# A change to a kernel

A Trainium2 kernel in raw Bass. Each change is traced through the code before it is run; then its result is given, and at the end why.

## The inputs

From the reference program:

~~~python
kernel_name = 'mk_seq_preln_d1_jaxref_r8_e559d8'
~~~

The reference program's inputs, by name, type and shape:

~~~text
L0_attn_x: float32 [4, 512, 256]
L0_attn_Wq: float32 [256, 256]
L0_attn_Wk: float32 [64, 256]
L0_attn_Wv: float32 [64, 256]
L0_attn_Wo: float32 [256, 256]
L0_ffn_gate_w: float32 [32, 256]
L0_ffn_w_gate_up: float32 [32, 256, 352]
L0_ffn_w_down: float32 [32, 176, 256]
L0_ffn_ws_gate_up: float32 [256, 704]
L0_ffn_ws_down: float32 [352, 256]
~~~

## The kernel

This version passes the check below. Parts that the changes do not touch are left out, as marked.

~~~python
from contextlib import ExitStack
import concourse.bass as bass
from concourse import mybir
F32 = mybir.dt.float32
BF16 = mybir.dt.bfloat16
U32 = mybir.dt.uint32
ALU = mybir.AluOpType
ACT = mybir.ActivationFunctionType
AX = mybir.AxisListType
P = 128
NB, S, H = 4, 512, 256
T = NB * S
NT = S // P
HK = H // P
NH, NKV = 16, 4
HD = H // NH
REP = NH // NKV
E, I, TOPK, C = 32, 176, 6, 48
G, TG = 8, 3
EG = E // G
ISH = 2 * I
SCALE_W = 16.0
EPS = 1e-5
ATT_SCALE = float(HD) ** -0.5
PAIRS = E // 2
SIDE = (1, 3, 5, 7, 9, 11)
CHAINS = [[j for j in range(PAIRS) if j not in SIDE], list(SIDE)]
CH = NB * NT // 2
SIDE_POOL = 5
MAIN = [(SIDE_POOL + n) % CH for n in range(CH)]
NY = 4
AHEAD = 8
ROWS = T + P
XW = H + E
MROW = 96
KR = 99
QPART = (0, 0, 1, 1, 0, 2)
KPART = (0, 1, 0, 1, 2, 0)
STEPS = NB * NKV
UNITS = STEPS * 16
LAG = 24
AVLAG = LAG + 6
NP = 3
NA, NS = 3, 2
END = UNITS + 78
PRE = [(10, "T0", 1), (11, "T1", 1), (14, "Q0", 2), (19, "Q1", 2), (24, "KV", 2), (27, "VT", 1)]
POST = [(31, "OT0", 1), (32, "OT1", 1), (35, "W0", 2), (38, "W1", 2), (48, "U0", 1), (49, "U1", 1),
        (51, "GL", 1), (52, "A0", 2), (54, "A1", 2), (56, "GT", 1), (57, "A2", 2), (59, "A3", 2),
        (62, "A4", 2), (64, "A5", 2), (68, "D0", 3), (71, "D1", 3), (76, "ST", 1)]
LAST = [(31, "OT0", 1), (32, "OT1", 1), (33, "W0", 1), (34, "W1", 1), (48, "U0", 1), (49, "U1", 1),
        (51, "GL", 1), (53, "GT", 1), (54, "A0", 2), (56, "A1", 2), (60, "A2", 2), (62, "A3", 2),
        (64, "ST", 1), (65, "A4", 2), (67, "A5", 2), (69, "D0", 3), (72, "D1", 1), (73, "KP", 1)]
PROLOGUE = ["T0", "T1", "Q0", "Q1", "KV", "VT"]
STACK_OUT, STACK_IN = 39, (44, 54)
FREE_EARLY = 64 * (NB - 2) + 48
FREE_ALL = UNITS + AVLAG + 2
NORM1, NORM2 = 0, 38
NSTATS, NAGGR, NAPPLY = (0, 1, 3, 4), 5, 7
def table():
    out = [(16 * (s + 1) + 2, "MT", s, 1) for s in range(STEPS)]
    out += [(16 * s + AVLAG + 15, "NT", s, 1) for s in range(STEPS)]
    out += [(64 * (b - 1) + u, n, b, w) for b in range(1, NB) for u, n, w in PRE]
    out += [(64 * (b + 1) + u, n, b, w) for b in range(NB - 1) for u, n, w in POST]
    out += [(64 * NB + u, n, NB - 1, w) for u, n, w in LAST]
    return sorted(out)
TABLE = table()
for (t0, n0, _, w0), (t1, n1, _, _) in zip(TABLE, TABLE[1:]):
    assert t0 + w0 <= t1, (t0, n0, w0, t1, n1)
ORDER = [(n, 0) for n in PROLOGUE] + [(n, b) for _, n, b, _ in TABLE]
PLACE = {p: n for n, p in enumerate(ORDER)}
def parts_at(t):
    return [((n, b), t - u, w) for u, n, b, w in TABLE if u <= t < u + w]
def products_at(t):
    return [(n, b) for u, n, b, w in TABLE if u + w - 1 == t]
def norms_at(t):
    out = [(0, t // 64 + 1)] if t % 64 == NORM1 and 0 <= t and t // 64 + 1 < NB else []
    return out + ([(1, t // 64 - 1)] if t % 64 == NORM2 and t >= 64 and t // 64 - 1 < NB else [])
NORMS = [(0, 0)] + [n for t in range(END) for n in norms_at(t)]
NORM_AT = {n: i + 1 for i, n in enumerate(NORMS)}
def moe_kernel(nc, x, wq, wkv, wo, gate, wsgu, wsd, wgu, wd, cosr, sinr, ident_in, keys_in, tri_in,
               emask_in, pad_in, out):
    x_scr = nc.dram_tensor("x_scr", [ROWS, XW], F32).ap()
    plane = nc.dram_tensor("plane", [4 * ROWS, H], F32).ap()
    q_scr = nc.dram_tensor("q_scr", [2, 3, H, S], BF16).ap()
    k_scr = nc.dram_tensor("k_scr", [2, 3, NKV * HD, S], BF16).ap()
    with ExitStack() as ctx:
        def sb(name, shape, dt=F32):
            return ctx.enter_context(nc.sbuf_tensor(name, shape, dt))
        def sem(name):
            return ctx.enter_context(nc.semaphore(name))
        ps_a = ctx.enter_context(nc.psum_tensor("ps_a", [P, 1, S], F32))
        ps_a2 = ctx.enter_context(nc.psum_tensor("ps_a2", [P, 1, S], F32))
        ps_a3 = ctx.enter_context(nc.psum_tensor("ps_a3", [P, 1, S], F32))
        ps_s = ctx.enter_context(nc.psum_tensor("ps_s", [P, NS, S], F32))
        ps_o = ctx.enter_context(nc.psum_tensor("ps_o", [P, 1, S], F32))
        ps_m = ctx.enter_context(nc.psum_tensor("ps_m", [P, 2, S], F32))
        score = [ps_a, ps_a2, ps_a3]
        xs = sb("xs", [P, NB * NT, H])
        wq_s, wkv_s = sb("wq_s", [P, HK, H]), sb("wkv_s", [P, HK, P])
        wo_s, gate_s = sb("wo_s", [P, HK, H]), sb("gate_s", [P, HK, E])
        wsgu_s, wsd_s = sb("wsgu_s", [P, HK, 2 * ISH]), sb("wsd_s", [P, 3, H])
        cos_s, sin_s = sb("cos_s", [P, S]), sb("sin_s", [P, S])
# ... lines 103 to 107 left out
        qa = early[:, 2 * NT * H:2 * NT * H + 3 * S].rearrange("p (c s) -> p c s", c=3)
        qb = early[:, 2 * NT * H + 3 * S:2 * NT * H + 6 * S].rearrange("p (c s) -> p c s", c=3)
        part = early[:, 2 * NT * H + 6 * S:].bitcast(BF16).rearrange("p (j c s) -> p j c s", j=3, c=3)
# ... lines 111 to 113 left out
        hs = late[:, NT * XW + HK * S:NT * XW + HK * S + 3 * S].rearrange("p (c s) -> p c s", c=3)
        th = late[:, NT * XW + HK * S + 3 * S:]
        vt, vs = sb("vt", [P, S]), sb("vs", [P, 2, NT, NKV, 2 * HD])
# ... lines 117 to 120 left out
        rstd, halfs = sb("rstd", [P, 2, NT]), sb("halfs", [P, NT])
# ... lines 122 to 126 left out
        cand, best = sb("cand", [P, C + P]), sb("best", [P, C])
        merged, best2 = sb("merged", [E, 4 * C]), sb("best2", [E, 64])
        idf, idz, idx = sb("idf", [P, 16]), sb("idz", [P, 16]), sb("idx", [P, 2, 16], U32)
        wslot, wtmp = sb("wslot", [P, PAIRS]), sb("wtmp", [P, PAIRS, E])
        zero = sb("zero", [P, XW])
        QSB, KSB, PTB = 2 * NH * S // 2, 2 * NKV * S // 2, NP * REP * S
        big = sb("big", [P, QSB + KSB + PTB])
        qs = big[:, 0:QSB].bitcast(BF16).rearrange("p (b h s) -> p b h s", b=2, h=NH)
        ks = big[:, QSB:QSB + KSB].bitcast(BF16).rearrange("p (b h s) -> p b h s", b=2, h=NKV)
        pt = big[:, QSB + KSB:].rearrange("p (n h s) -> p n h s", n=NP, h=REP)
        EWG, EWD = HK * 2 * I, 2 * H
        NOWN = 6
        NEARLY = 5
        NRING = 7
        ew = [sb(f"ew{n}", [P, EWG + EWD]) for n in range(NOWN)]
# ... lines 142 to 155 left out
        FREE = big[:, (NRING - 4) * (EWG + EWD):(NRING - 4) * (EWG + EWD) + 16 * H]
        fin = [t[:, 4 * H * n:4 * H * n + 4 * H].rearrange("p (a i o) -> p a i o", a=2, i=2)
               for t in (late, FREE) for n in range(CH // 2)]
        assert at0 <= QSB + KSB + PTB, (at0, QSB + KSB + PTB)
        d_x = [sem(f"d_x{b}") for b in range(NB)]
        d_c0, d_c1 = sem("d_c0"), sem("d_c1")
        d_wqkv, d_wsh = sem("d_wqkv"), sem("d_wsh")
        d_ew = [sem(f"d_ew{n}") for n in range(NOWN + NEARLY + NRING)]
        d_part = [sem("d_part0"), sem("d_part1")]
        d_stack = [sem("d_stack0"), sem("d_stack1")]
        d_mrow = [sem("d_mrow0"), sem("d_mrow1")]
        d_scr, d_zero, d_merge = sem("d_scr"), sem("d_zero"), sem("d_merge")
        d_gather, d_plane = [sem(f"d_gather{j}") for j in range(PAIRS)], [sem("d_plane0"), sem("d_plane1")]
        d_fin, d_out = [sem(f"d_fin{n}") for n in range(CH)], sem("d_out")
        s_const, s_dve, s_pool = sem("s_const"), sem("s_dve"), sem("s_pool")
        s_p1, s_max = sem("s_p1"), sem("s_max")
        s_p2, s_exp = sem("s_p2"), sem("s_exp")
        s_av, s_out = sem("s_av"), sem("s_out")
        m_full = [sem("m_full0"), sem("m_full1")]
        m_taken = [sem("m_taken0"), sem("m_taken1")]
        s_stat, s_var, s_rstd, s_xn = sem("s_stat"), sem("s_var"), sem("s_rstd"), sem("s_xn")
        s_roped, s_hi, s_res, s_mid, s_lo = ([sem(f"s_{n}{c}") for c in range(3)]
                                             for n in ("roped", "hi", "res", "mid", "lo"))
        s_mrow, s_tanh, s_keys = sem("s_mrow"), sem("s_tanh"), sem("s_keys")
# ... lines 180 to 184 left out
        RING = [(e % (NOWN + NEARLY + NRING), e // (NOWN + NEARLY + NRING)) for e in range(E)]
        def bank(p):
            return ps_m[:, PLACE[p] % 2, :]
        def wait_bank(eng, p):
            n = PLACE[p]
            if n >= 2:
                eng.wait_ge(m_taken[n % 2], n // 2)
        def wait_product(eng, p):
            eng.wait_ge(m_full[PLACE[p] % 2], PLACE[p] // 2 + 1)
        def full(p):
            return m_full[PLACE[p] % 2]
        def taken(p):
            return m_taken[PLACE[p] % 2]
        def wait_taken(eng, p):
            eng.wait_ge(m_taken[PLACE[p] % 2], PLACE[p] // 2 + 1)
        def wait_added(eng, j):
            c = int(j in SIDE)
            eng.wait_ge(d_plane[c], 16 * (CHAINS[c].index(j) + 1))
        def wait_side(eng, m):
            if m < SIDE_POOL:
                eng.wait_ge(s_side, m + 1)
            else:
                eng.wait_ge(s_fin, m - SIDE_POOL + 1)
        block = ctx.enter_context(nc.Block())
        @block.sync
        def _(sp):
            for b in range(NB):
                sp.dma_start(xs[:, NT * b:NT * b + NT, :],
                             x[S * b:S * b + S, :].rearrange("(i p) h -> p i h", p=P)).then_inc(d_x[b], 16)
                if b == 0:
                    sp.dma_start(ident[:, :], ident_in).then_inc(d_c0, 16)
                    sp.dma_start(wq_s[:, :, :], wq.rearrange("(k p) o -> p k o", p=P)).then_inc(d_wqkv, 16)
                    sp.dma_start(wkv_s[:, :, :], wkv.rearrange("(k p) o -> p k o", p=P)).then_inc(d_wqkv, 16)
                    sp.dma_start(cos_s[:, :], cosr).then_inc(d_c0, 16)
                    sp.dma_start(sin_s[:, :], sinr).then_inc(d_c0, 16)
            def stack_out(b):
                q = b % 2
                for c in range(3):
                    sp.wait_ge(s_lo[c], b + 1)
                if b >= 2:
                    sp.wait_ge(d_stack[q], 16 * 12 * (b // 2))
                for j in range(3):
                    for m in range(2):
                        sp.dma_start(q_scr[q, j, P * m:P * m + P, :], part[:, j, m, :]).then_inc(d_part[q], 16)
                    sp.dma_start(k_scr[q, j, :, :], part[0:NKV * HD, j, 2, :]).then_inc(d_part[q], 16)
            def stack_in(b, blocks):
                q = b % 2
                sp.wait_ge(d_part[q], 16 * 9 * (b // 2 + 1))
                if b >= 2:
                    sp.wait_ge(s_p2, 64 * (b - 1))
                for r in blocks:
                    sp.dma_start(qs[16 * r:16 * r + 16, q, :, :],
                                 q_scr[q, QPART[r]].rearrange("(h d) s -> d h s", d=HD)).then_inc(d_stack[q], 16)
                    sp.dma_start(ks[16 * r:16 * r + 16, q, :, :],
                                 k_scr[q, KPART[r]].rearrange("(h d) s -> d h s", d=HD)).then_inc(d_stack[q], 16)
            def weights(e):
                n, turn = RING[e]
                if turn >= 1:
                    sp.wait_ge(e_dn, (e - (NOWN + NEARLY + NRING)) // 2 + 1)
                t = ew[n]
                sp.dma_start(t[:, 0:EWG].rearrange("p (k f) -> p k f", k=HK),
                             wgu[e].rearrange("(k p) f -> p k f", p=P)).then_inc(d_ew[n], 16)
                sp.dma_start(t[:, EWG:EWG + H], wd[e, 0:P, :]).then_inc(d_ew[n], 16)
                sp.dma_start(t[0:I - P, EWG + H:EWG + EWD], wd[e, P:I, :]).then_inc(d_ew[n], 16)
            sp.wait_ge(s_const, 1)
            stack_out(0)
            stack_in(0, range(6))
            sp.dma_start(wo_s[:, :, :], wo.rearrange("(k p) o -> p k o", p=P)).then_inc(d_c1, 16)
            sp.dma_start(gate_s[:, :, :], gate.rearrange("(k p) o -> p k o", p=P)).then_inc(d_c1, 16)
            sp.dma_start(keys[:, :, :], keys_in).then_inc(d_c1, 16)
            sp.dma_start(tri[:, :, :], tri_in).then_inc(d_c1, 16)
            sp.dma_start(emask[:, :, :], emask_in).then_inc(d_c1, 16)
            sp.dma_start(pad[:, :], pad_in).then_inc(d_c1, 16)
            sp.dma_start(wsgu_s[:, :, :], wsgu.rearrange("(k p) o -> p k o", p=P)).then_inc(d_wsh, 16)
            sp.dma_start(wsd_s[:, 0:2, :], wsd[0:2 * P, :].rearrange("(k p) o -> p k o", p=P)).then_inc(d_wsh, 16)
            sp.dma_start(wsd_s[0:ISH - 2 * P, 2, :], wsd[2 * P:ISH, :]).then_inc(d_wsh, 16)
            sp.dma_start(x_scr[T:ROWS, :], zero[:, :]).then_inc(d_scr, 16)
            for t in range(END + 1):
                for name, b in products_at(t - 1):
# ... lines 264 to 272 left out
                    if name == "ST":
# ... lines 274 to 276 left out
                        if b == NB - 1:
                            sp.wait_ge(s_best, NB)
                            for i in range(NT):
                                sp.dma_start(merged[:, C * i:C * i + C],
# ... lines 281 to 287 left out
                if t % 8 == 3 and t // 8 < ROWS // P:
                    n = 4 * (t // 8)
                    sp.dma_start(plane[P * n:P * n + 4 * P, :].rearrange("(i p) h -> p i h", p=P),
                                 zero[:, None, 0:H].broadcast_to([P, 4, H])).then_inc(d_zero, 16)
                if t == FREE_EARLY + 4:
                    sp.wait_ge(s_pad0, 1)
# ... lines 294 to 301 left out
            for c in (1, 0):
                wait_added(sp, CHAINS[c][-1])
                for n in range(CH):
# ... lines 305 to 307 left out
                    for half in range(2):
                        row = (2 * c + half) * ROWS + 2 * P * m
                        sp.dma_start(fin[m][:, half, :, :],
                                     plane[row:row + 2 * P, :].rearrange("(i p) h -> p i h", p=P)).then_inc(d_fin[m], 16)
            sp.wait_ge(d_out, 16 * NB * 2)
        @block.tensor
        def _(pe):
            def product(p, part=0, parts=1):
# ... lines 316 to 320 left out
                        pe.wait_ge(d_c0, 16 * 3)
                    pe.wait_ge(s_xn, NORM_AT[0, b])
                    wait_bank(pe, p)
                    for i in range(NT):
                        mm = pe.transpose(bank(p)[:, P * i:P * i + P], xn[:, i, P * k:P * k + P], ident[:, :])
                elif name in ("Q0", "Q1", "KV"):
                    if name == "Q0" and first:
                        if b == 0:
                            pe.wait_ge(d_wqkv, 32)
                        wait_taken(pe, ("T0", b))
                        wait_taken(pe, ("T1", b))
                    w = wkv_s[:, :, :] if name == "KV" else wq_s[:, :, P * int(name[1]):P * int(name[1]) + P]
                    if first:
# ... lines 334 to 336 left out
                elif name == "VT":
                    wait_taken(pe, ("KV", b))
                    wait_bank(pe, p)
                    for i in range(NT):
# ... lines 341 to 351 left out
                elif name in ("OT0", "OT1"):
                    k = int(name[2])
                    wait_taken(pe, ("NT", NKV * b + NKV - 1))
                    wait_bank(pe, p)
                    for i in range(NT):
# ... lines 357 to 419 left out
            for name in PROLOGUE:
                product((name, 0))
            for t in range(END):
                if t < UNITS:
                    s, hl, i = t // 16, t // 4 % 4, t % 4
                    b, g = s // NKV, s % NKV
                    if s % NKV == 0 and t % 16 == 0:
                        pe.wait_ge(d_stack[b % 2], 16 * 12 * (b // 2 + 1))
                    if t >= NA:
                        pe.wait_ge(s_max, t - NA + 1)
                    pe.matmul(score[t % NA][:, 0, :], qs[0:MROW, b % 2, REP * g + hl, P * i:P * i + P],
                              ks[0:MROW, b % 2, g, :], start=True, stop=True).then_inc(s_p1, 1)
                v = t - LAG
                if 0 <= v < UNITS:
                    s, kt, hl = v // 16, v // 4 % 4, v % 4
                    b, g = s // NKV, s % NKV
                    if v % 16 == 0:
                        pe.wait_ge(d_mrow[s % 2], 16 * 3 * (s // 2 + 1))
                    if v >= NS:
                        pe.wait_ge(s_exp, v - NS + 1)
                    pe.matmul(ps_s[:, v % NS, :], ks[0:KR, b % 2, g, P * kt:P * kt + P],
                              qs[0:KR, b % 2, REP * g + hl, :], start=True, stop=True).then_inc(s_p2, 1)
                if 0 <= t - AVLAG < UNITS and (t - AVLAG) % 4 == 0:
                    n = (t - AVLAG) // 4
# ... lines 444 to 447 left out
                    if kt == 0 and s % NKV == 0:
                        wait_taken(pe, ("VT", s // NKV))
                    for hl in range(REP):
                        mm = pe.matmul(ps_o[32 * hl:32 * hl + 32, 0, :], vs[:, s // NKV % 2, kt, s % NKV, :],
# ... lines 452 to 455 left out
            def x_turn(j):
                pe.wait_ge(d_gather[j], 16)
                if j >= 2:
                    pe.wait_ge(e_xtc, j - 1)
                for k in range(HK):
                    mm = pe.transpose(score[j % 2][:, 0, P * k:P * k + P], xg[:, j, P * k:P * k + P], ident[:, :])
                mm.then_inc(e_xt, 1)
# ... lines 463 to 477 left out
            def act_turn(j):
                pe.wait_ge(e_act, j + 1)
                if j >= 1:
                    pe.wait_ge(e_atc, j)
                pe.transpose(ps_o[:, 0, 0:P], egu[:, 2 + j % 2, 0:P], ident[:, :])
                pe.transpose(ps_o[0:I - P, 0, P:2 * P], egu[:, 2 + j % 2, P:I], ident[:, :]).then_inc(e_at, 1)
            def down(j):
                pe.wait_ge(e_atc, j + 1)
                if j >= 2:
                    pe.wait_ge(e_y, j - 1)
                for k in range(2):
                    for half in range(2):
                        w = ew[RING[2 * j + half][0]]
                        mm = pe.matmul(ps_m[64 * half:64 * half + 64, j % 2, 0:H],
                                       eat[:, j % 2, k, 64 * half:64 * half + 64],
                                       w[:, EWG + H * k:EWG + H * k + H],
                                       start=(k == 0), stop=(k == 1), skip_group_check=True)
                mm.then_inc(e_dn, 1)
# ... lines 496 to 507 left out
        def _(act):
            def consume(p):
                name, b = p
                if name in ("T0", "T1", "U0", "U1"):
                    dst = (xt if name[0] == "T" else xrt)[:, int(name[1]), :]
                    wait_product(act, p)
                    if name == "T0" and b > 0:
                        wait_product(act, ("KV", b - 1))
                    if name == "U0" and b > 0:
                        wait_product(act, ("A5", b - 1))
                    nc.scalar.activation(dst, bank(p), ACT.Copy).then_inc(taken(p), 1)
                if name in ("OT0", "OT1"):
                    wait_product(act, p)
                    if name == "OT0" and b > 0:
                        wait_product(act, ("W1", b - 1))
                    nc.scalar.activation(ot[:, int(name[2]), :], bank(p), ACT.Copy).then_inc(taken(p), 1)
                if name == "KV":
                    wait_product(act, p)
                    act.wait_ge(s_keys, b + 1)
                    if b > 0:
                        wait_product(act, ("VT", b - 1))
                    nc.scalar.activation(vt[64:P, :], bank(p)[64:P, :], ACT.Copy).then_inc(taken(p), 1)
                if name == "VT":
                    wait_product(act, p)
                    if b >= 2:
                        act.wait_ge(s_av, 16 * (b - 1))
                    nc.scalar.activation(vs[:, b % 2, :, :, 0:HD],
                                         bank(p)[:, 0:NT * NKV * HD].rearrange("p (i g d) -> p i g d", i=NT, g=NKV),
                                         ACT.Copy).then_inc(taken(p), 1)
                if name == "GL":
                    wait_product(act, p)
                    nc.scalar.activation(lgt[:, :], bank(p)[:, 0:P], ACT.Copy).then_inc(taken(p), 1)
                if name in ("A1", "A3", "A5"):
                    c = int(name[1]) // 2
                    g = (f"A{2 * c}", b)
                    m = min(P, ISH - P * c)
                    wait_product(act, g)
                    if (c, b) != (0, 0):
                        wait_taken(act, (f"A{2 * c - 1}", b) if c else ("A5", b - 1))
                    nc.scalar.activation(th[0:m, :], bank(g)[0:m, :], ACT.Tanh, scale=0.5).then_inc(s_tanh, 1)
            def apply(kind, b, half):
                if half == 0:
                    act.wait_ge(s_rstd, NORM_AT[kind, b])
                    if kind == 0 and b > 0:
                        wait_product(act, ("T1", b - 1))
                        wait_product(act, ("T0", b - 1))
                    if kind == 1 and b > 0:
                        act.wait_ge(d_scr, 16 * (b + 1))
                for i in (2 * half, 2 * half + 1):
                    ins = nc.scalar.activation(xn[:, i, :] if kind == 0 else xr[:, i, 0:H], xs[:, NT * b + i, :],
                                               ACT.Identity, bias=shift[:, kind, i:i + 1],
                                               scale=rstd[:, kind, i:i + 1])
                if half == 1:
                    ins.then_inc(s_xn, 1)
            def gate_exp(b):
                act.wait_ge(s_mask, b + 1)
                nc.scalar.activation(ex[:, :, :], lg[:, :, :], ACT.Exp).then_inc(s_ex, 1)
            def high(p):
                c = ("Q0", "Q1", "KV").index(p[0])
                m = P if c < 2 else NKV * HD
                act.wait_ge(s_roped[c], p[1] + 1)
                if p[1] > 0:
                    act.wait_ge(d_part[(p[1] - 1) % 2], 16 * 9 * ((p[1] - 1) // 2 + 1))
                nc.scalar.activation(part[0:m, 0, c, :], qa[0:m, c, :], ACT.Copy).then_inc(s_hi[c], 1)
            def middle(p):
                c = ("Q0", "Q1", "KV").index(p[0])
                m = P if c < 2 else NKV * HD
                act.wait_ge(s_res[c], p[1] + 1)
                nc.scalar.activation(part[0:m, 1, c, :], qa[0:m, c, :], ACT.Copy).then_inc(s_mid[c], 1)
            apply(0, 0, 0)
            apply(0, 0, 1)
            for name in PROLOGUE[:5]:
                consume((name, 0))
            for name in ("Q0", "Q1", "KV"):
                high((name, 0))
                middle((name, 0))
            consume(("VT", 0))
            for t in range(END + 1):
                v = t - LAG
                if 0 <= v < UNITS:
                    n, hl = v // 4, v % 4
                    act.wait_ge(s_p2, v + 1)
                    if n >= NP and hl == 0:
                        act.wait_ge(s_av, n - NP + 1)
# ... lines 592 to 639 left out
        def _(pool):
            count = [0]
            def link(ins):
                count[0] += 1
                ins.then_inc(s_pool, 1)
                pool.wait_ge(s_pool, count[0])
            def rope(p):
                name, b = p
                c = ("Q0", "Q1", "KV").index(name)
                m = P if c < 2 else NKV * HD
                if c == 2:
                    pool.wait_ge(s_keys, b + 1)
                else:
                    wait_taken(pool, p)
                g = nc.gpsimd
                link(g.tensor_tensor(qb[0:m, c, :], qb[0:m, c, :], sin_s[0:m, :], ALU.mult))
                g.tensor_tensor(qa[0:m, c, :], qa[0:m, c, :], qb[0:m, c, :], ALU.add).then_inc(s_roped[c], 1)
                pool.wait_ge(s_roped[c], b + 1)
                pool.wait_ge(s_hi[c], b + 1)
                g.tensor_tensor(qa[0:m, c, :], qa[0:m, c, :], part[0:m, 0, c, :], ALU.subtract).then_inc(s_res[c], 1)
                pool.wait_ge(s_res[c], b + 1)
                pool.wait_ge(s_mid[c], b + 1)
                g.tensor_tensor(part[0:m, 2, c, :], qa[0:m, c, :], part[0:m, 1, c, :],
                                ALU.subtract).then_inc(s_lo[c], 1)
            def root(n, which):
                pool.wait_ge(s_var, n)
                link(nc.gpsimd.tensor_tensor(rstd[:, which, :], rstd[:, which, :], halfs[:, :], ALU.pow))
                nc.gpsimd.tensor_tensor(shift[:, which, :], shift[:, which, :], rstd[:, which, :],
                                        ALU.mult).then_inc(s_rstd, 1)
            root(1, 0)
            rope(("KV", 0))
            for t in range(END + 1):
                for kind, bb in norms_at(t - NAGGR):
                    root(NORM_AT[kind, bb], kind)
                for p in products_at(t - 1):
                    if p[0] in ("Q0", "Q1", "KV"):
                        rope(p)
            pool.wait_ge(s_idx, 2)
            pool.wait_ge(d_scr, 16 * (NB + 1))
            pool.wait_ge(s_pad1, 1)
            for j in range(-AHEAD, PAIRS):
                if j + AHEAD < PAIRS:
# ... lines 682 to 685 left out
                if j == 0:
                    pool.wait_ge(d_zero, 16 * (ROWS // P))
                if j >= 0:
                    c = int(j in SIDE)
                    pool.wait_ge(e_y, j + 1)
                    if j != CHAINS[c][0]:
                        wait_added(pool, CHAINS[c][CHAINS[c].index(j) - 1])
                    nc.gpsimd.indirect_dma_start(out=plane, in_=ey[:, j % NY, :], in_offset=None,
                                                 out_offset=bass.IndirectOffsetOnAxis(ap=idx[:, 1, j:j + 1], axis=0),
                                                 compute_op=ALU.add).then_inc(d_plane[c], 16)
            wait_taken(pool, ("D1", NB - 1))
            for m in range(SIDE_POOL):
                x2 = xs[:, 2 * m:2 * m + 2, :]
                pool.wait_ge(d_fin[m], 32)
                link(nc.gpsimd.tensor_tensor(x2, x2, fin[m][:, 0, :, :], ALU.add))
                nc.gpsimd.tensor_tensor(x2, x2, fin[m][:, 1, :, :], ALU.add).then_inc(s_side, 1)
            for c in range(2):
                wait_added(pool, CHAINS[c][-1])
        @block.vector
        def _(dve):
            count = [0]
            def link(ins):
                count[0] += 1
                ins.then_inc(s_dve, 1)
                dve.wait_ge(s_dve, count[0])
            V = nc.vector
            for tile in (zero, cand, best2):
                V.memset(tile[:], 0.0)
            V.memset(wsd_s[ISH - 2 * P:P, 2, :], 0.0)
            V.memset(hs[ISH - 2 * P:P, 2, :], 0.0)
            for n in range(NOWN):
                V.memset(ew[n][:, EWG + H:EWG + EWD], 0.0)
            V.memset(halfs[:], -0.5)
            V.memset(ks[MROW:P, :, :, :], 1.0)
            V.memset(vs[:, :, :, :, HD:2 * HD], 1.0).then_inc(s_const, 1)
            dve.wait_ge(s_const, 1)
            def stats(kind, b, i):
                if kind == 0 and i == 0:
                    dve.wait_ge(d_x[b], 16)
                V.bn_stats(stat[:, kind, i, :], xs[:, NT * b + i, :]).then_inc(s_stat, 1)
            def aggregate(kind, b):
                dve.wait_ge(s_stat, NT * NORM_AT[kind, b])
                for i in range(NT):
                    ins = V.bn_aggr(agg[:, kind, i, :], stat[:, kind, i, :])
                link(ins)
                if kind == 0 and b > 0 or kind == 1 and b > 0:
                    dve.wait_ge(s_xn, NORM_AT[kind, b - 1])
                V.tensor_scalar(rstd[:, kind, :], agg[:, kind, :, 1], EPS, None, ALU.add)
                V.tensor_scalar(shift[:, kind, :], agg[:, kind, :, 0], -1.0, None, ALU.mult).then_inc(s_var, 1)
            def logits(b, p):
                wait_product(dve, p)
                V.tensor_copy(lg[:, :, :], bank(p)[:, 0:P].rearrange("p (i e) -> p i e", i=NT)).then_inc(taken(p), 1)
                wait_taken(dve, p)
                link(V.tensor_reduce(gs[:, :, :], lg[:, :, :].rearrange("p i (g e) -> p (i g) e", g=G), AX.X, ALU.max))
            def compare(b):
                for i in range(NT):
                    mine = gs[:, i, :, None].broadcast_to([P, G, G])
                    other = gs[:, i, None, :].broadcast_to([P, G, G])
                    V.tensor_tensor(cmp[:, i, :, :], other, mine, ALU.is_gt)
                    ins = V.tensor_tensor(eq[:, i, :, :], other, mine, ALU.is_equal)
                link(ins)
                for i in range(NT):
                    ins = V.tensor_tensor(eq[:, i, :, :], eq[:, i, :, :], tri[:, :, :], ALU.mult)
                link(ins)
            def mask(b):
                link(V.tensor_tensor(cmp[:, :, :, :], cmp[:, :, :, :], eq[:, :, :, :], ALU.add))
                link(V.tensor_reduce(rank[:, :, :], cmp[:, :, :, :].rearrange("p i a c -> p (i a) c"), AX.X, ALU.add))
                link(V.tensor_scalar(rank[:, :, :], rank[:, :, :], TG - 0.5, None, ALU.is_lt))
                keep = rank[:, :, :].rearrange("p i g -> p (i g)")[:, :, None].broadcast_to([P, NT * G, EG])
                lgv = lg[:, :, :].rearrange("p i (g e) -> p (i g) e", g=G)
                link(V.tensor_tensor(lgv, lgv, keep, ALU.mult))
                link(V.tensor_reduce(exs[:, :, 0], lg[:, :, :], AX.X, ALU.max))
                V.tensor_tensor(lg[:, :, :], lg[:, :, :], exs[:, :, 0:1].broadcast_to([P, NT, E]),
                                ALU.subtract).then_inc(s_mask, 1)
            def best_probs(b):
                dve.wait_ge(s_ex, b + 1)
                V.tensor_reduce(exs[:, :, 1], ex[:, :, :], AX.X, ALU.add)
                for i in range(NT):
                    ins = V.max(top[:, i, :], ex[:, i, :])
                link(ins)
                V.reciprocal(exs[:, :, 2:3], exs[:, :, 1:2])
                link(V.memset(top[:, :, TOPK:8], -5.0))
            def mark(b):
                for i in range(NT):
                    ins = V.match_replace(out=rep[:, i, :], in_to_replace=top[:, i, :], in_values=ex[:, i, :],
                                          imm_value=-1.0)
                link(ins)
            def choose(b):
                link(V.tensor_scalar(exs[:, :, 3:4], exs[:, :, 2:3], SCALE_W, None, ALU.mult))
                V.tensor_scalar(sel[:, :, :], rep[:, :, :], 0.0, None, ALU.is_lt).then_inc(s_sel, 1)
                V.tensor_tensor(xr[:, :, H:XW], ex[:, :, :], exs[:, :, 3:4].broadcast_to([P, NT, E]),
                                ALU.mult).then_inc(s_row, 1)
            def next_keys(src, dst, r):
                if r:
                    link(V.match_replace(out=src, in_to_replace=dst[:, 8 * r - 8:8 * r], in_values=src,
                                         imm_value=0.0))
                return V.max(dst[:, 8 * r:8 * r + 8], src)
            def best_round(b, r):
                if b > 0 and r == 0:
                    dve.wait_ge(s_best, b)
                link(next_keys(cand[:, :], best, r))
                if r == C // 8 - 1:
                    V.tensor_copy(cand[:, 0:C], best[:, :]).then_inc(s_best, 1)
            def consume(p):
                name, b = p
                if name in ("Q0", "Q1", "KV"):
                    c = ("Q0", "Q1", "KV").index(name)
                    n = 3 * b + c
                    m = P if c < 2 else NKV * HD
                    wait_product(dve, p)
                    if p == ("Q0", 0):
                        dve.wait_ge(d_c0, 48)
                    if b > 0:
                        dve.wait_ge(s_lo[c], b)
                    V.stream_shuffle(qb[0:m, c, :], bank(p)[0:m, :], [i ^ 8 for i in range(32)])
                    V.tensor_tensor(qa[0:m, c, :], bank(p)[0:m, :], cos_s[0:m, :],
                                    ALU.mult).then_inc(s_keys if c == 2 else taken(p), 1)
                if name == "NT":
                    wait_product(dve, p)
                    if b >= 1:
                        wait_taken(dve, ("NT", b - 1))
                    if b % NKV == 0 and b > 0:
                        wait_product(dve, ("OT1", b // NKV - 1))
                    o = bank(p).rearrange("p (i h d) -> p i h d", i=NT, h=REP)
                    link(V.reciprocal(rec[:, :, :], o[:, :, :, HD]))
                    g = b % NKV
                    V.tensor_tensor(od[:, :, 64 * g:64 * g + 64].rearrange("p i (h d) -> p i h d", h=REP),
                                    o[:, :, :, 0:HD], rec[:, :, :, None].broadcast_to([P, NT, REP, HD]),
                                    ALU.mult).then_inc(taken(p), 1)
                if name == "MT":
                    wait_product(dve, p)
# ... lines 817 to 820 left out
                    link(V.scalar_tensor_tensor(out=mr[:, :], in0=bank(p)[0:16, 0:P], scalar=-1.0, in1=row[:, 0, :],
                                                op0=ALU.mult, op1=ALU.subtract))
                    V.tensor_copy(row[:, 1, :], mr[:, :]).then_inc(taken(p), 1)
                    wait_taken(dve, p)
                    V.tensor_tensor(row[:, 2, :], mr[:, :], row[:, 1, :], ALU.subtract).then_inc(s_mrow, 1)
                if name in ("W0", "W1", "D0", "D1"):
                    i = NT * b + 2 * int(name[1])
                    wait_product(dve, p)
                    V.tensor_tensor(xs[:, i:i + 2, :], xs[:, i:i + 2, :],
                                    bank(p).rearrange("p (n h) -> p n h", n=2), ALU.add).then_inc(taken(p), 1)
                    wait_taken(dve, p)
                if name == "GT":
                    logits(b, p)
                if name in ("A1", "A3", "A5"):
# ... lines 835 to 841 left out
                    V.scalar_tensor_tensor(out=hs[0:m, c, :], in0=th[0:m, :], scalar=1.0, in1=bank(g)[0:m, :],
                                           op0=ALU.add, op1=ALU.mult).then_inc(taken(g), 1)
                    wait_taken(dve, g)
                    V.scalar_tensor_tensor(out=hs[0:m, c, :], in0=hs[0:m, c, :], scalar=0.5, in1=bank(p)[0:m, :],
                                           op0=ALU.mult, op1=ALU.mult).then_inc(taken(p), 1)
                if name == "KP":
                    wait_product(dve, p)
                    keyp = bank(p)[:, 0:PAIRS]
                    V.tensor_scalar(idz[:, :], keyp, 0.0, pad[:, 0:1], ALU.is_equal, ALU.mult)
                    V.tensor_scalar(idf[:, :], keyp, -1.0, float(T), ALU.mult, ALU.add).then_inc(taken(p), 1)
                    wait_taken(dve, p)
                    link(V.tensor_tensor(idf[:, :], idf[:, :], idz[:, :], ALU.add))
                    V.tensor_copy(idx[:, 0, :], idf[:, :]).then_inc(s_idx, 1)
                    V.tensor_tensor(idx[:, 1, :], idf[:, :], pad[:, 1:1 + PAIRS], ALU.add).then_inc(s_idx, 1)
                if name == "ST":
                    wait_product(dve, p)
                    if b == 0:
                        dve.wait_ge(d_c1, 16 * 6)
                    V.tensor_tensor(cand[:, C:C + P], bank(p)[:, 0:P], keys[:, b, :], ALU.mult).then_inc(taken(p), 1)
                    wait_taken(dve, p)
                    for r in range(C // 8 if b == NB - 1 else 1):
                        best_round(b, r)
            for i in range(NT):
                stats(0, 0, i)
            aggregate(0, 0)
            def first_queries(c):
                dve.wait_ge(taken((f"Q{c}", 0)), PLACE[f"Q{c}", 0] // 2 + 1)
                link(V.tensor_tensor(qb[:, c, :], qb[:, c, :], sin_s[:, :], ALU.mult))
                V.tensor_tensor(qa[:, c, :], qa[:, c, :], qb[:, c, :], ALU.add).then_inc(s_roped[c], 1)
                dve.wait_ge(s_roped[c], 1)
                dve.wait_ge(s_hi[c], 1)
                V.tensor_tensor(qa[:, c, :], qa[:, c, :], part[:, 0, c, :], ALU.subtract).then_inc(s_res[c], 1)
                dve.wait_ge(s_res[c], 1)
                dve.wait_ge(s_mid[c], 1)
                V.tensor_tensor(part[:, 2, c, :], qa[:, c, :], part[:, 1, c, :], ALU.subtract).then_inc(s_lo[c], 1)
            for name in PROLOGUE:
                consume((name, 0))
            first_queries(0)
            first_queries(1)
            for t in range(END + 1):
                if t < UNITS:
                    s, u = t // 16, t % 16
                    dve.wait_ge(s_p1, t + 1)
                    if u == 0 and s >= 2:
                        wait_product(dve, ("MT", s - 2))
# ... lines 887 to 899 left out
                    for p in products_at(t - 1 - r):
                        if p[0] == "ST" and p[1] < NB - 1:
                            best_round(p[1], r)
                if t == FREE_EARLY:
                    for c in range(3):
                        dve.wait_ge(s_lo[c], NB)
                    dve.wait_ge(d_part[(NB - 1) % 2], 16 * 9 * (NB // 2))
                    for n in range(NOWN, NOWN + NEARLY):
                        ins = V.memset(ew[n][:, EWG + H:EWG + EWD], 0.0)
                    ins.then_inc(s_pad0, 1)
                if t == FREE_ALL:
                    dve.wait_ge(s_av, UNITS // 4)
                    for n in range(NOWN + NEARLY, NOWN + NEARLY + NRING):
                        V.memset(ew[n][:, EWG + H:EWG + EWD], 0.0)
                    V.memset(eat[:, :, 1, :], 0.0).then_inc(s_pad1, 1)
                if ("ST", NB - 1) in products_at(t - 8):
                    dve.wait_ge(d_merge, 16 * NT)
                    for r in range(C // 8):
                        ins = next_keys(merged[:, :], best2, r)
                        if r < C // 8 - 1:
                            link(ins)
                    ins.then_inc(s_tk, 1)
            def slot_weight(j):
                dve.wait_ge(d_gather[j], 16)
                V.tensor_tensor_reduce(out=wtmp[:, j, :], in0=xg[:, j, H:XW], in1=emask[:, j, :], scale=1.0,
                                       scalar=0.0, op0=ALU.mult, op1=ALU.add,
                                       accum_out=wslot[:, j:j + 1]).then_inc(s_ws, 1)
            def add_planes(m, turn):
                x2 = xs[:, 2 * m:2 * m + 2, :]
                if turn and m < SIDE_POOL:
                    wait_side(dve, m)
                dve.wait_ge(d_fin[m], 32 * (turn + 1))
                link(V.tensor_tensor(x2, x2, fin[m][:, 0, :, :], ALU.add))
                V.tensor_tensor(x2, x2, fin[m][:, 1, :, :], ALU.add).then_inc(s_fin, 1)
            for j in range(-1, PAIRS):
                n = j + 1
# ... lines 936 to 941 left out
                if n < PAIRS:
# ... lines 943 to 948 left out
                    V.scalar_tensor_tensor(out=a, in0=a, scalar=0.5, in1=ps_s[:, n % 2, I:2 * I],
                                           op0=ALU.mult, op1=ALU.mult).then_inc(e_act, 1)
                    slot_weight(n)
            for m in range(SIDE_POOL, CH):
# ... lines 953 to 955 left out
def kernel(**inputs):
# ... lines 957 to 967 left out
    arrays = {
# ... lines 969 to 975 left out
        "cosr": np.tile(np.cos(ang), (P // HD, 1)).astype(f),
        "sinr": np.tile(np.sin(ang) * sign, (P // HD, 1)).astype(f),
# ... lines 978 to 984 left out
    args = [nc.dram_tensor(f"in_{k}", v.shape, mybir.dt.from_np(v.dtype), kind="ExternalInput").ap()
            for k, v in arrays.items()]
    out = nc.dram_tensor("out_0", (T, H), F32, kind="ExternalOutput").ap()
# ... lines 988 to 991 left out
~~~

## The check

Each version is built for the chip and then run in the instruction-level simulator with its race detector on. The run must end, and the outputs must be finite and agree with the reference within bounds. A version can fail by a data race, a semaphore race, a deadlock, NaN or inf, wrong values, a read of memory that it has not written, or a refusal by the build. The simulator fills memory that was never written with NaN and refuses most reads of bytes that still belong to an earlier tile. The race detector takes semaphore waits and drains, with what follows from them, as order. Queue order serves between TensorE's matmuls and transposes, except in the row-tile case below; on another engine it does not order a compute instruction's write after an earlier compute instruction's read, whatever the distance. It also counts as data races, when nothing orders them, two engines on one PSUM bank and 32-partition quadrant, reads included; two matmuls from different row tiles of one tiling mode into one bank and quadrant; and two Pool instructions in which different Q7 cores both read or both write the same 16 partitions, the cores being counted from each operand's start partition. A wait on an engine's compute instruction covers its earlier compute instructions. Most reads of SBUF or PSUM bytes last written under another tensor's name are refused, padding included.

## Change 1, to the kernel above

~~~diff
--- before.py
+++ after.py
@@ -50,7 +50,8 @@
 LAST = [(31, "OT0", 1), (32, "OT1", 1), (33, "W0", 1), (34, "W1", 1), (48, "U0", 1), (49, "U1", 1),
         (51, "GL", 1), (53, "GT", 1), (54, "A0", 2), (56, "A1", 2), (60, "A2", 2), (62, "A3", 2),
         (64, "ST", 1), (65, "A4", 2), (67, "A5", 2), (69, "D0", 3), (72, "D1", 1), (73, "KP", 1)]
-PROLOGUE = ["T0", "T1", "Q0", "Q1", "KV", "VT"]
+PROLOGUE = ["T0", "T1", "KV", "Q0", "Q1", "VT"]
+PARTED, STACKED = (3, 9, 3 + 9, 9 + 9), (6, 12, 6 + 12, 12 + 12)
 STACK_OUT, STACK_IN = 39, (44, 54)
 FREE_EARLY = 64 * (NB - 2) + 48
 FREE_ALL = UNITS + AVLAG + 2
@@ -162,12 +163,13 @@
         d_wqkv, d_wsh = sem("d_wqkv"), sem("d_wsh")
         d_ew = [sem(f"d_ew{n}") for n in range(NOWN + NEARLY + NRING)]
         d_part = [sem("d_part0"), sem("d_part1")]
+        d_first, d_begin = [sem(f"d_first{n}") for n in range(6)], sem("d_begin")
         d_stack = [sem("d_stack0"), sem("d_stack1")]
         d_mrow = [sem("d_mrow0"), sem("d_mrow1")]
         d_scr, d_zero, d_merge = sem("d_scr"), sem("d_zero"), sem("d_merge")
         d_gather, d_plane = [sem(f"d_gather{j}") for j in range(PAIRS)], [sem("d_plane0"), sem("d_plane1")]
         d_fin, d_out = [sem(f"d_fin{n}") for n in range(CH)], sem("d_out")
-        s_const, s_dve, s_pool = sem("s_const"), sem("s_dve"), sem("s_pool")
+        s_const, s_ones, s_dve, s_pool = sem("s_const"), sem("s_ones"), sem("s_dve"), sem("s_pool")
         s_p1, s_max = sem("s_p1"), sem("s_max")
         s_p2, s_exp = sem("s_p2"), sem("s_exp")
         s_av, s_out = sem("s_av"), sem("s_out")
@@ -213,8 +215,8 @@
                              x[S * b:S * b + S, :].rearrange("(i p) h -> p i h", p=P)).then_inc(d_x[b], 16)
                 if b == 0:
                     sp.dma_start(ident[:, :], ident_in).then_inc(d_c0, 16)
+                    sp.dma_start(wkv_s[:, :, :], wkv.rearrange("(k p) o -> p k o", p=P)).then_inc(d_wqkv, 16)
                     sp.dma_start(wq_s[:, :, :], wq.rearrange("(k p) o -> p k o", p=P)).then_inc(d_wqkv, 16)
-                    sp.dma_start(wkv_s[:, :, :], wkv.rearrange("(k p) o -> p k o", p=P)).then_inc(d_wqkv, 16)
                     sp.dma_start(cos_s[:, :], cosr).then_inc(d_c0, 16)
                     sp.dma_start(sin_s[:, :], sinr).then_inc(d_c0, 16)
             def stack_out(b):
@@ -222,14 +224,15 @@
                 for c in range(3):
                     sp.wait_ge(s_lo[c], b + 1)
                 if b >= 2:
-                    sp.wait_ge(d_stack[q], 16 * 12 * (b // 2))
+                    sp.wait_ge(d_stack[q], 16 * STACKED[b - 2])
+                    sp.wait_ge(d_begin, 16 * 12)
                 for j in range(3):
                     for m in range(2):
                         sp.dma_start(q_scr[q, j, P * m:P * m + P, :], part[:, j, m, :]).then_inc(d_part[q], 16)
                     sp.dma_start(k_scr[q, j, :, :], part[0:NKV * HD, j, 2, :]).then_inc(d_part[q], 16)
             def stack_in(b, blocks):
                 q = b % 2
-                sp.wait_ge(d_part[q], 16 * 9 * (b // 2 + 1))
+                sp.wait_ge(d_part[q], 16 * PARTED[b])
                 if b >= 2:
                     sp.wait_ge(s_p2, 64 * (b - 1))
                 for r in blocks:
@@ -246,9 +249,41 @@
                              wgu[e].rearrange("(k p) f -> p k f", p=P)).then_inc(d_ew[n], 16)
                 sp.dma_start(t[:, EWG:EWG + H], wd[e, 0:P, :]).then_inc(d_ew[n], 16)
                 sp.dma_start(t[0:I - P, EWG + H:EWG + EWD], wd[e, P:I, :]).then_inc(d_ew[n], 16)
+            def first_out(c, j, ready):
+                sp.wait_ge(ready[c], 1)
+                dst = k_scr[0, j, :, :] if c == 2 else q_scr[0, j, P * c:P * c + P, :]
+                sp.dma_start(dst, part[0:NKV * HD if c == 2 else P, j, c, :]).then_inc(
+                    d_part[0] if c == 1 else d_first[3 * (c == 2) + j], 16)
+            def first_in(c, j):
+                if c != 1:
+                    sp.wait_ge(d_first[3 * (c == 2) + j], 16)
+                for r in range(6):
+                    if c == 2 and KPART[r] == j:
+                        sp.dma_start(ks[16 * r:16 * r + 16, 0, :, :],
+                                     k_scr[0, j].rearrange("(h d) s -> d h s", d=HD)).then_inc(d_begin, 16)
+                    if c < 2 and QPART[r] == j:
+                        sp.dma_start(qs[16 * r:16 * r + 16, 0, 8 * c:8 * c + 8, :],
+                                     q_scr[0, j, P * c:P * c + P, :].rearrange("(h d) s -> d h s", d=HD)
+                                     ).then_inc(d_stack[0] if c else d_begin, 16)
+            first_out(2, 0, s_hi)
+            first_out(2, 1, s_mid)
+            first_out(0, 0, s_hi)
+            first_in(2, 0)
+            first_out(2, 2, s_lo)
+            first_out(0, 1, s_mid)
+            first_in(2, 1)
+            first_in(0, 0)
+            first_out(0, 2, s_lo)
+            first_in(2, 2)
+            first_in(0, 1)
+            first_in(0, 2)
+            first_out(1, 0, s_hi)
+            first_out(1, 1, s_mid)
+            first_out(1, 2, s_lo)
+            sp.wait_ge(d_part[0], 16 * PARTED[0])
+            for j in range(3):
+                first_in(1, j)
             sp.wait_ge(s_const, 1)
-            stack_out(0)
-            stack_in(0, range(6))
             sp.dma_start(wo_s[:, :, :], wo.rearrange("(k p) o -> p k o", p=P)).then_inc(d_c1, 16)
             sp.dma_start(gate_s[:, :, :], gate.rearrange("(k p) o -> p k o", p=P)).then_inc(d_c1, 16)
             sp.dma_start(keys[:, :, :], keys_in).then_inc(d_c1, 16)
@@ -324,7 +359,7 @@
                     for i in range(NT):
                         mm = pe.transpose(bank(p)[:, P * i:P * i + P], xn[:, i, P * k:P * k + P], ident[:, :])
                 elif name in ("Q0", "Q1", "KV"):
-                    if name == "Q0" and first:
+                    if name == ("KV" if b == 0 else "Q0") and first:
                         if b == 0:
                             pe.wait_ge(d_wqkv, 32)
                         wait_taken(pe, ("T0", b))
@@ -423,8 +458,12 @@
                 if t < UNITS:
                     s, hl, i = t // 16, t // 4 % 4, t % 4
                     b, g = s // NKV, s % NKV
-                    if s % NKV == 0 and t % 16 == 0:
-                        pe.wait_ge(d_stack[b % 2], 16 * 12 * (b // 2 + 1))
+                    if t == 0:
+                        pe.wait_ge(d_begin, 16 * 12)
+                    if t == 32:
+                        pe.wait_ge(d_stack[0], 16 * STACKED[0])
+                    if t % 64 == 0 and t > 0:
+                        pe.wait_ge(d_stack[b % 2], 16 * STACKED[b])
                     if t >= NA:
                         pe.wait_ge(s_max, t - NA + 1)
                     pe.matmul(score[t % NA][:, 0, :], qs[0:MROW, b % 2, REP * g + hl, P * i:P * i + P],
@@ -433,6 +472,8 @@
                 if 0 <= v < UNITS:
                     s, kt, hl = v // 16, v // 4 % 4, v % 4
                     b, g = s // NKV, s % NKV
+                    if v == 0:
+                        pe.wait_ge(s_ones, 1)
                     if v % 16 == 0:
                         pe.wait_ge(d_mrow[s % 2], 16 * 3 * (s // 2 + 1))
                     if v >= NS:
@@ -567,7 +608,8 @@
                 m = P if c < 2 else NKV * HD
                 act.wait_ge(s_roped[c], p[1] + 1)
                 if p[1] > 0:
-                    act.wait_ge(d_part[(p[1] - 1) % 2], 16 * 9 * ((p[1] - 1) // 2 + 1))
+                    act.wait_ge(d_part[(p[1] - 1) % 2], 16 * PARTED[p[1] - 1])
+                    act.wait_ge(d_begin, 16 * 12)
                 nc.scalar.activation(part[0:m, 0, c, :], qa[0:m, c, :], ACT.Copy).then_inc(s_hi[c], 1)
             def middle(p):
                 c = ("Q0", "Q1", "KV").index(p[0])
@@ -576,12 +618,16 @@
                 nc.scalar.activation(part[0:m, 1, c, :], qa[0:m, c, :], ACT.Copy).then_inc(s_mid[c], 1)
             apply(0, 0, 0)
             apply(0, 0, 1)
-            for name in PROLOGUE[:5]:
-                consume((name, 0))
-            for name in ("Q0", "Q1", "KV"):
-                high((name, 0))
-                middle((name, 0))
+            consume(("T0", 0))
+            consume(("T1", 0))
+            high(("KV", 0))
+            consume(("KV", 0))
+            middle(("KV", 0))
+            high(("Q0", 0))
+            middle(("Q0", 0))
             consume(("VT", 0))
+            high(("Q1", 0))
+            middle(("Q1", 0))
             for t in range(END + 1):
                 v = t - LAG
                 if 0 <= v < UNITS:
@@ -667,7 +713,9 @@
                 nc.gpsimd.tensor_tensor(shift[:, which, :], shift[:, which, :], rstd[:, which, :],
                                         ALU.mult).then_inc(s_rstd, 1)
             root(1, 0)
-            rope(("KV", 0))
+            nc.gpsimd.memset(ks[MROW:P, :, :, :], 1.0)
+            nc.gpsimd.memset(vs[:, :, :, :, HD:2 * HD], 1.0).then_inc(s_ones, 1)
+            rope(("Q1", 0))
             for t in range(END + 1):
                 for kind, bb in norms_at(t - NAGGR):
                     root(NORM_AT[kind, bb], kind)
@@ -709,16 +757,6 @@
                 ins.then_inc(s_dve, 1)
                 dve.wait_ge(s_dve, count[0])
             V = nc.vector
-            for tile in (zero, cand, best2):
-                V.memset(tile[:], 0.0)
-            V.memset(wsd_s[ISH - 2 * P:P, 2, :], 0.0)
-            V.memset(hs[ISH - 2 * P:P, 2, :], 0.0)
-            for n in range(NOWN):
-                V.memset(ew[n][:, EWG + H:EWG + EWD], 0.0)
-            V.memset(halfs[:], -0.5)
-            V.memset(ks[MROW:P, :, :, :], 1.0)
-            V.memset(vs[:, :, :, :, HD:2 * HD], 1.0).then_inc(s_const, 1)
-            dve.wait_ge(s_const, 1)
             def stats(kind, b, i):
                 if kind == 0 and i == 0:
                     dve.wait_ge(d_x[b], 16)
@@ -793,7 +831,7 @@
                     n = 3 * b + c
                     m = P if c < 2 else NKV * HD
                     wait_product(dve, p)
-                    if p == ("Q0", 0):
+                    if p == ("KV", 0):
                         dve.wait_ge(d_c0, 48)
                     if b > 0:
                         dve.wait_ge(s_lo[c], b)
@@ -863,21 +901,43 @@
                         best_round(b, r)
             for i in range(NT):
                 stats(0, 0, i)
+            V.memset(halfs[:], -0.5)
             aggregate(0, 0)
-            def first_queries(c):
-                dve.wait_ge(taken((f"Q{c}", 0)), PLACE[f"Q{c}", 0] // 2 + 1)
-                link(V.tensor_tensor(qb[:, c, :], qb[:, c, :], sin_s[:, :], ALU.mult))
-                V.tensor_tensor(qa[:, c, :], qa[:, c, :], qb[:, c, :], ALU.add).then_inc(s_roped[c], 1)
+            for tile in (zero, cand, best2):
+                V.memset(tile[:], 0.0)
+            V.memset(wsd_s[ISH - 2 * P:P, 2, :], 0.0)
+            V.memset(hs[ISH - 2 * P:P, 2, :], 0.0)
+            for n in range(NOWN):
+                ins = V.memset(ew[n][:, EWG + H:EWG + EWD], 0.0)
+            ins.then_inc(s_const, 1)
+            def rotate(c):
+                m = P if c < 2 else NKV * HD
+                if c == 2:
+                    dve.wait_ge(s_keys, 1)
+                else:
+                    wait_taken(dve, (f"Q{c}", 0))
+                link(V.tensor_tensor(qb[0:m, c, :], qb[0:m, c, :], sin_s[0:m, :], ALU.mult))
+                V.tensor_tensor(qa[0:m, c, :], qa[0:m, c, :], qb[0:m, c, :], ALU.add).then_inc(s_roped[c], 1)
+            def rest(c):
+                m = P if c < 2 else NKV * HD
                 dve.wait_ge(s_roped[c], 1)
                 dve.wait_ge(s_hi[c], 1)
-                V.tensor_tensor(qa[:, c, :], qa[:, c, :], part[:, 0, c, :], ALU.subtract).then_inc(s_res[c], 1)
+                V.tensor_tensor(qa[0:m, c, :], qa[0:m, c, :], part[0:m, 0, c, :], ALU.subtract).then_inc(s_res[c], 1)
+            def low(c):
+                m = P if c < 2 else NKV * HD
                 dve.wait_ge(s_res[c], 1)
                 dve.wait_ge(s_mid[c], 1)
-                V.tensor_tensor(part[:, 2, c, :], qa[:, c, :], part[:, 1, c, :], ALU.subtract).then_inc(s_lo[c], 1)
-            for name in PROLOGUE:
-                consume((name, 0))
-            first_queries(0)
-            first_queries(1)
+                V.tensor_tensor(part[0:m, 2, c, :], qa[0:m, c, :], part[0:m, 1, c, :],
+                                ALU.subtract).then_inc(s_lo[c], 1)
+            consume(("KV", 0))
+            rotate(2)
+            consume(("Q0", 0))
+            rest(2)
+            rotate(0)
+            consume(("Q1", 0))
+            low(2)
+            rest(0)
+            low(0)
             for t in range(END + 1):
                 if t < UNITS:
                     s, u = t // 16, t % 16
@@ -903,7 +963,7 @@
                 if t == FREE_EARLY:
                     for c in range(3):
                         dve.wait_ge(s_lo[c], NB)
-                    dve.wait_ge(d_part[(NB - 1) % 2], 16 * 9 * (NB // 2))
+                    dve.wait_ge(d_part[(NB - 1) % 2], 16 * PARTED[NB - 1])
                     for n in range(NOWN, NOWN + NEARLY):
                         ins = V.memset(ew[n][:, EWG + H:EWG + EWD], 0.0)
                     ins.then_inc(s_pad0, 1)
~~~

### Trace

1. Hunks in order.
- `PROLOGUE` becomes T0, T1, KV, Q0, Q1, VT, which moves `PLACE` and the `ps_m` banks. New counts `PARTED`, `STACKED`.
- New semaphores `d_first[0..5]`, `d_begin`, `s_ones`.
- `wkv_s` loads before `wq_s`, both on `d_wqkv`.
- `stack_out`/`stack_in` waits use the new counts.
- `first_out`/`first_in` replace the batch-0 stacking and run before `sp.wait_ge(s_const, 1)`.
- PE: prologue waits move to KV; waits on `d_begin`, `d_stack`, `s_ones`.
- ACT: `high` waits; new prologue order.
- Pool: memsets of `ks[MROW:P]` and `vs[..., HD:2*HD]`; ropes Q1.
- DVE: memsets moved after the stats; `rotate`/`rest`/`low`; `dve.wait_ge(s_const, 1)` removed; `FREE_EARLY` count.

2. Banks. PLACE: T0 0, T1 1, KV 2, Q0 3, Q1 4, VT 5. KV and Q1 use bank 0, Q0 and VT bank 1. `taken(KV)` comes from ACT's `vt` copy, after `s_keys >= 1`, so DVE's reads of that bank are finished. Q1 needs `m_taken0 >= 2` (ACT's KV copy), VT needs `m_taken1 >= 2` (DVE's Q0). PE waits for T0, T1 taken and `d_wqkv` 32 at KV, now the first reader; 32 is the full count of both loads.

3. Can the prologue lock? DVE consume KV gives `s_keys`, then `rotate(2)` gives `s_roped[2]`. ACT `high(KV)` gives `s_hi[2]`, and consume KV frees bank 0, so PE issues Q1, and VT once DVE's Q0 has freed bank 1. DVE consume Q0, then `rest(2)` gives `s_res[2]`, ACT `middle(KV)`. DVE `rotate(0)`, ACT `high(Q0)`. DVE consume Q1, `low(2)`, `rest(0)`, ACT `middle(Q0)`, DVE `low(0)`. Pool `rope(Q1)` follows `taken(Q1)`, and ACT `high`/`middle(Q1)` interleave with it. Every wait has an earlier producer.

4. DMA counts. `d_part[0]`: three `first_out(1, j)` give 48 = 16·3, then batch 2 adds nine, total 12 = `PARTED[2]`. `d_part[1]`: 9, 18. `d_begin`: KPART gives 3+2+1 = 6 loads, QPART for c=0 another 6, total 12. `d_stack[0]`: 6, then 18; `d_stack[1]`: 12, 24. All match. Each `d_first` has one DMA and one wait at 16. Batch 2's increments of `d_part[0]` follow SP's own wait at 48, and its `d_stack[0]` increments follow `s_p2 >= 64`, which is past PE's wait at t=32.

5. Heads. Steps s=0,1 read heads 0..7 (c=0, `d_begin`). t=32 is s=2, heads 8..11, behind `d_stack[0]` 96. The second matmul reaches v=32 at t=56, later on the same PE stream. The `qs` slices `8*c:8*c+8` are disjoint, and 128 rows = 8 heads × 16.

6. Reuse of `part` and scratch. `high` for batch 1 waits `d_part[0]` 48 and `d_begin` 192. Every `d_begin` load follows its `d_first` wait, so all nine batch-0 reads of `part` are covered. `middle` and Pool's low write follow through `s_hi`. `stack_out(2)` waits `d_stack[0]` 96 and `d_begin` 192 before rewriting `q_scr[0]`.

7. Dropped `s_const` before stacking. The loads write `ks[0:96]`, the memset writes partitions 96..127, so the bytes are disjoint. PE reads `ks[0:KR]` first at v=0, after `s_ones`, and `vs` at t=30, later still. ACT's VT copy writes columns `0:HD` only. `halfs` is covered by `link(ins)` and `s_var` before Pool's `pow`. `zero`, `wsd_s` and `ew` DMAs follow SP's `s_const` wait. For DVE itself, `cand` and `best2` are covered by DVE's later waits on its own instructions, such as the link in `rotate(2)`.

8. Pool neighbours. The stream is now: `pow` (linked), `shift` multiply with `s_rstd`, memset `ks[96:128]`, memset `vs` with `s_ones`, then `rope(Q1)`. Pool never waits on `s_ones`, nor between the two memsets. The Trainium skill, "GPSIMD Engine Reference", states that consecutive Pool instructions are no barrier between Q7 cores. So the rule on different cores writing the same 16 partitions must be tested.

9. Core count. The check counts cores from each operand's start partition. The `ks` memset starts at 96 with 32 partitions, so core 0 writes partitions 96..111 and core 1 writes 112..127. The `vs` memset starts at 0, so core 6 writes 96..111 and core 7 writes 112..127. Two different cores write the same 16 partitions. The rule is worded in partitions, with no condition on bytes, and it includes read/read pairs, so it does not concern data dependence and the different tensors `big` and `vs` do not lift it.

10. Does any line order them? Between `nc.gpsimd.memset(ks[MROW:P, :, :, :], 1.0)` and `nc.gpsimd.memset(vs[...], 1.0).then_inc(s_ones, 1)` there is no increment, wait or drain. The preceding `shift` multiply also writes 96..127 from cores 6 and 7, and Pool does not wait on `s_rstd` before the `ks` memset, which makes a second unordered pair and the earlier one. Every other printed Pool operand starts at partition 0; this memset is the first with an offset start. Before the change it ran on DVE, where the rule does not apply.

11. Later Pool writes. `rope(Q1)` waits `taken(Q1)`. That chain runs DVE ← PE ← ACT ← `s_rstd`, which covers the `shift` multiply but not the memsets issued after it. The `qb` write on 0..127 is therefore a third unordered partner of the `ks` memset.

12. Legality. Both memsets target SBUF, which Pool may write. Start 96 with 32 partitions is one quadrant. `rope(Q1)` reads only SBUF. DVE's two-input operands all start at partition 0. Eight more semaphores: the listed ones come to under 130, with 256 on the core, of which some are reserved.

13. Left out: the bodies of `product`, the calls of `stack_out`/`stack_in` for b ≥ 1, and the `d_mrow` writes. The verdict does not rest on them.

14. Weighing. Counts, banks, ordering of the DMAs and the prologue chain all close. The fault left is the Pool memset of `ks[96:128]`, unordered against the `shift` multiply before it and the `vs` memset after it, with cores 0/1 against 6/7 on partitions 96..127. No wait exists on any schedule, and it comes at the start of the run, right after the first `root`. The remaining doubt is whether the detector applies the rule across disjoint bytes; as worded it does. The forecast is a data race on the Pool engine.

Verdict before the run: it fails with a data race (chance of passing: 17 in 100).

### Result

The version failed with a data race.

~~~text
RaceCondition: Serialization hazard (Pool instruction with Q7 core 6 writing SBUF partitions 96-111 then Pool instruction with Q7 core 0 writing SBUF partitions 96-111): the earlier instruction is Pool instruction #7 and engine Pool is only synchronized with Pool instructions through #6 when the current instruction issues; two Q7 cores both reading, or both writing, the same 16 SBUF partitions at the same time can corrupt data and hang the Pool engine (seen on trn2 hardware). Make the Pool engine wait for the earlier instruction's completion before it issues the current one.
Earlier instruction:
I-3844 :  PL TensorTensor wait:S[s_pool]>=1 out=[dt.float32@shift_set:[[8, 128], [1, 4]]] in=[dt.float32@shift_set:[[8, 128], [1, 4]], dt.float32@rstd_set:[[8, 128], [1, 4]]] op=AluOpType.mult  update:S[s_rstd]++1
Current instruction:
I-3845 :  PL Memset out=[dt.bfloat16@big_set+3162112:[[32768, 32], [1, 4096]]] mode=Const constant=16256 
~~~

## Trying a fix

Steps 9 and 10 found it: I-3844, the `shift` multiply that raises `s_rstd`, writes partitions 96-111 from core 6, and I-3845, the `ks` memset starting at 96, from core 0, unordered. A repair must separate that memset from all neighbours; first and linked, one wait suffices.

~~~diff
--- before.py
+++ after.py
@@ -713,6 +713,6 @@
                 nc.gpsimd.tensor_tensor(shift[:, which, :], shift[:, which, :], rstd[:, which, :],
                                         ALU.mult).then_inc(s_rstd, 1)
+            link(nc.gpsimd.memset(ks[MROW:P, :, :, :], 1.0))
             root(1, 0)
-            nc.gpsimd.memset(ks[MROW:P, :, :, :], 1.0)
             nc.gpsimd.memset(vs[:, :, :, :, HD:2 * HD], 1.0).then_inc(s_ones, 1)
             rope(("Q1", 0))
~~~

With nothing before it, the `ks` memset has only later neighbours, and its wait on `s_pool` completes before `pow`, the `shift` multiply, the `vs` memset and `rope(("Q1", 0))`, which all start at partition 0. The `link` counter shifts by one consistently. `s_ones` still follows both memsets, and the new wait depends on no other engine. The remaining risk is a second fault hidden behind the first, in the reordered prologue or in left-out lines. Chance of passing: 87 in 100.

The patched version passed the check.

The run confirms that the linked `ks` memset, placed ahead of `root(1, 0)`, passes the check with the rest of the change kept; the patched version was not run on a chip. It cures the fault and adds no more order than the rule needs. It gives up no overlap of `pow` with that memset: in the failed version the linked `pow` was already complete before the memset was issued. Waiting on `s_rstd` after `root` and linking the memset there is another place.

## Why change 1 failed

The deciding rule comes from the check's description and the message: two different Q7 cores may not both write, or both read, the same 16 partitions unordered. Before the change this memset ran on VectorE, where the rule does not apply. By the message, the overlap can corrupt data and hang the Pool engine on trn2.

The trace in hindsight. Steps 9 and 10 decided it, and they hold: step 9 counted cores from the start partition, and step 10 named the earlier unordered pair, the one reported. The doubt in step 14 is settled: the rule applies across different tensors. The other pairs, with the `vs` memset (step 10) and the `qb` write (step 11), were not reported; the patched version has neither, since Pool waits for the `ks` memset before it issues anything else. Step 7's cover for the `ew` DMAs, and step 12's semaphore total, rested partly on left-out lines.

To carry over. When a compute instruction is added to or moved onto the Pool engine, count the Q7 cores from each operand's start partition. Wherever different cores of two Pool instructions both read, or both write, the same 16 partitions, check that Pool waits for the earlier one's completion before it issues the later one, even where the tensors differ or other Pool instructions stand between the two.
